# A change to a kernel

A Trainium2 kernel in raw Bass. Each change is traced through the code before it is run; then its result is given, and at the end why.

## The kernel

This version passes the check below. Parts that the changes do not touch are left out, as marked.

~~~python
from contextlib import ExitStack
import concourse.bass as bass
from concourse import mybir
FP32 = mybir.dt.float32
FP16 = mybir.dt.float16
BF16 = mybir.dt.bfloat16
I32 = mybir.dt.int32
I16 = mybir.dt.int16
ALU = mybir.AluOpType
ACT = mybir.ActivationFunctionType
AX = mybir.AxisListType
P = 128
N = 6250
E = 200000
D = 128
F = 64
HEADS = 8
DK = D // HEADS
# ... lines 19 to 21 left out
NB = -(-N // P)
NP = NB * P
NL = N - (NB - 1) * P
T = -(-E // P)
TF = E // P
# ... lines 27 to 30 left out
NW = N // WD
# ... lines 32 to 38 left out
WPP = 5
WT = 3
WE = WT * P
NWT = NW * WT
COVER = ((0, 7), (1, 10), (5, 10))
AT_LO, AT_CODE = 4384, 0
TW = 15
WP = NW // WPP
GT = 4
GE = GT * P
GP = 2 * P
NG = -(-(E // GP + 1 + NB) // 8) * 4
# ... lines 51 to 57 stand in the diff
OWN = 10
KT = TF // P
STEPS = [(KT * P, TF - KT * P)] + [(g * P + a, n) for g in range(KT) for a, n in ((0, 43), (43, 43), (86, 42))]
CH = 391
NCH = 4
TC = CH * NCH
BK = 50
WORDS = 8
GRAPH = sum(-(-n // WORDS) * WORDS for n in (TC, 2 * TC, RR * SG * REC))
LATE = 11 * D
CONV = (3 * NALL + 1, 6, 16, 4, 6 * NALL, 512, 3 * NB, REC) + 8 * (P,) + (P // 2, P // 2)
SMALL = sum(-(-n // WORDS) * WORDS for n in CONV)
# ... lines 70 to 76 left out
class Chain:
    def __init__(self, engine, sem, base=0):
        self.engine, self.sem, self.n, self.base = engine, sem, 0, base
    def link(self, ins):
        ins.then_inc(self.sem, 1)
        self.n += 1
        self.engine.wait_ge(self.sem, self.base + self.n)
        return ins
def column(of):
    return of.rearrange("(p c) -> p c", c=1)
class Kernel:
# ... lines 88 to 91 left out
    def sem(self, name):
        if name not in self.sems:
            self.sems[name] = self.stack.enter_context(self.nc.semaphore(name))
        return self.sems[name]
    def sb(self, name, shape, dt, stack=None):
        return (stack or self.stack).enter_context(self.nc.sbuf_tensor(name, shape, dt))
def build(nc, io, out, upto=9):
# ... lines 99 to 113 stand in the diff
        k.vecs = k.sb("vecs", [P, 4], FP32)
        k.thr = k.sb("thr", [P, WPP], FP32)
        k.wlo, k.wcode = (of[:, at:at + NWT].bitcast(FP16).rearrange("p (g j c o) -> p g j c o", j=WPP, c=WT, o=2)
                          for of, at in ((k.deg, AT_LO), (k.h, AT_CODE)))
        k.iota, k.identb = k.sb("iota_b", [P, P], BF16), k.sb("identb", [P, P], BF16)
        with ExitStack() as graph:
            k.pos = k.sb("pos", [P, TC], I32, graph)
            k.dl = k.sb("dl", [P, TC, 2], I32, graph)
            k.recs = k.sb("recs", [P, RR, SG, REC], FP32, graph)
            k.wqkv, k.bqkv = k.sb("wqkv", [P, 3, D], FP32, graph), k.sb("bqkv", [P, 4, D], FP32, graph)
            k.we = k.sb("we", [P, 2, D], FP32, graph)
            k.wo, k.bo = k.sb("wo", [P, D], FP32, graph), k.sb("bo", [P, D], FP32, graph)
            k.ticks, k.par = k.sb("ticks", [P, 3 * NALL + 1], FP32, graph), k.sb("par", [P, 6], FP32, graph)
            k.sc, k.isc = k.sb("sc", [P, 16], FP32, graph), k.sb("isc", [P, 4], I32, graph)
# ... lines 128 to 134 left out
            pool_prep, dve_prep, pe_prep, act_prep, sp_prep = prepare(k)
            pool_adj, dve_adj, pe_adj, act_adj, sp_adj = adjacency(k)
            dve_conv, pe_conv, act_conv, sp_conv = convolve(k)
        with ExitStack() as late:
# ... lines 139 to 145 stand in the diff
                dve_proj, pe_proj, act_proj, sp_proj = project(k, attention)
                pool_att, dve_att, pe_att, act_att, sp_att = attend(k)
        with ExitStack() as last:
            k.sb("attention_rest", [P, GRAPH + LATE + SMALL], FP32, last)
            dve_fin, pe_fin, act_fin, sp_fin = finish(k, out)
        with nc.Block() as block:
            @block.gpsimd
            def _(g):
# ... lines 154 to 157 left out
            def _(sp):
# ... lines 159 to 165 left out
            def _(pe):
# ... lines 167 to 173 left out
            def _(act):
# ... lines 175 to 181 left out
            def _(v):
# ... lines 183 to 189 left out
def prepare(k):
    nc = k.nc
    with ExitStack() as s:
        sb = lambda name, shape, dt: k.sb(name, shape, dt, s)
        src_n, dst_n = (sb(n, [P, TC], I32) for n in ("src_n", "dst_n"))
        i1 = sb("i1", [P, TC], I32)
        heads = k.h[:, NWT:NWT + TF].bitcast(I32)
# ... lines 197 to 204 left out
        at = sb("begins", [P, 4, WPP], FP32)
        ati = sb("ati", [P, 2, WPP], I32)
        below = sb("below", [P, WPP], FP32)
        found = sb("found", [P, 12], FP32)
# ... lines 209 to 222 left out
        zero = sb("zero", [P, TC], FP32)
# ... lines 224 to 227 left out
        gf = zero[0:1, 0:NPR + 1]
        tpl = k.deg[:, 0:TPL * REC].rearrange("p (k c) -> p k c", c=REC)
        io = k.io
        sem = k.sem
        got_s = sem("edges_s_loaded")
        got_n, consts = sem("edges_n_loaded"), sem("a_consts")
        TEMPLATE, COUNTING, ALL = 1, 2, 3
# ... lines 235 to 240 left out
        sums = sem("prep_sums")
# ... lines 242 to 246 left out
        PS = k.ps
# ... lines 248 to 250 left out
        def sp_prep(sp):
            sp.wait_ge(made, TAILS)
            sp.dma_start(src_n[:, 0:TF], io["src_cols"]).then_inc(got_s, 16)
            sp.dma_start(src_n[0:TE, TF:TF + 1], io["src"][full:E].rearrange("(p c) -> p c", c=1)).then_inc(got_s, 16)
            sp.dma_start(heads[0:WP, :], io["dst_cols"][0:1, :].broadcast_to([WP, TF])).then_inc(heads_loaded, 16)
            runs = lambda of: of[0:KT * P * P].rearrange("(g q p) -> q g p", q=P, p=P)
            into = lambda t: t[:, 0:KT * P].rearrange("q (g p) -> q g p", p=P)
# ... lines 258 to 269 stand in the diff
            nc.gpsimd.memset(zc[:, 49:50], 1.0)
            nc.gpsimd.iota(k.thr[:, :], [[WD, WPP]], base=0, channel_multiplier=WD * WPP, allow_small_or_imprecise_dtypes=True)
            nc.gpsimd.memset(zc[:, 113:114], 1.0).then_inc(consts, 1)
# ... lines 273 to 299 left out
            for j in range(WPP):
                nc.gpsimd.indirect_dma_start(out=rows[0:WP, j, :], out_offset=None, in_=io["dst"][0:full].rearrange("(t p) -> t p", p=P),
                                             in_offset=bass.IndirectOffsetOnAxis(ap=ati[0:WP, 0, j:j + 1], axis=0)).then_inc(rows_loaded, 16)
            g.wait_ge(index_known, 2)
            for of, to in (("src", wsrc), ("dst", wdst)):
                for j in range(WPP):
                    nc.gpsimd.indirect_dma_start(out=to[0:WP, j, :], out_offset=None, in_=io[of].rearrange("(e o) -> e o", o=1),
                                                 in_offset=bass.IndirectOffsetOnAxis(ap=ati[0:WP, 1, j:j + 1], axis=0)).then_inc(rows_loaded, 16)
        def dve_prep(v):
            ch = Chain(v, sem("a_dve_chain"))
# ... lines 310 to 335 left out
            R = 113
# ... lines 337 to 358 left out
            V.tensor_copy(ati[0:WP, 0, :], at[0:WP, 0, :]).then_inc(index_known, 1)
# ... lines 360 to 375 left out
            for j in range(WPP):
                L(V.tensor_scalar(junk[j % 2][0:WP, 0:P], rowf[0:WP, j, :], k.thr[0:WP, j:j + 1], None, ALU.is_lt, ALU.add,
                                  accum_out=at[0:WP, 1, j:j + 1]))
            L(V.scalar_tensor_tensor(at[0:WP, 2, :], at[0:WP, 0, :], float(P), at[0:WP, 1, :], ALU.mult, ALU.add))
            L(V.tensor_scalar(at[0:WP, 2, :], at[0:WP, 2, :], float(E - WE), None, ALU.min))
            V.tensor_copy(ati[0:WP, 1, :], at[0:WP, 2, :]).then_inc(index_known, 1)
# ... lines 382 to 388 stand in the diff
            v.wait_ge(placed, BK + 1)
            V.tensor_copy(k.pos[:, KT * P:TC], posf[:, KT * P:TC]).then_inc(sem("positions_ready"), 1)
            for x in range(KT // 4):
# ... lines 392 to 402 stand in the diff
            L(V.tensor_single_scalar(flat(codef).bitcast(I32), flat(wsrc), P - 1, ALU.bitwise_and))
            V.tensor_copy(flat(lof), flat(codef).bitcast(I32)).then_inc(halves_made, 1)
            L(V.tensor_single_scalar(flat(wsrc), flat(wsrc), 7, ALU.arith_shift_right))
# ... lines 406 to 418 left out
            V.tensor_reduce(found[0:WP, 9:10], found[0:WP, 6:6 + WT], AX.X, ALU.add).then_inc(made, 1)
            V.tensor_tensor(flat(codef), flat(codef), flat(wdst).bitcast(FP32), ALU.add).then_inc(halves_made, 1)
            for j in range(WPP):
                v.wait_ge(turned, WPP + j + 1)
# ... lines 423 to 433 stand in the diff
            nc.scalar.activation(sel[:, :, :], selc[:, :].rearrange("p (b o) -> p b o", o=1).broadcast_to([P, BK, P]), ACT.Copy).then_inc(sel_ready, 1)
            act.wait_ge(made, HEADS_F)
            for j in range(WPP):
                if j >= 2:
                    act.wait_ge(heads_counted, j - 1)
                nc.scalar.activation(junk[j % 2][0:WP, :], headf[0:WP, :], ACT.Sign, bias=below[0:WP, j:j + 1],
                                     accum_out=at[0:WP, 0, j:j + 1]).then_inc(heads_counted, 1)
            act.wait_ge(sums, GE_SUMMED)
            for j in range(WPP):
                act.wait_ge(turned, j + 1)
                nc.scalar.activation(k.wlo[:, :, j, :, :].rearrange("p g c o -> p c g o"), twice(PS, j), ACT.Copy).then_inc(taken, 1)
        def pe_prep(pe):
            pe.wait_ge(consts, COUNTING)
            pe.sem_inc(eqf_a, MS)
            pe.sem_inc(placed, 1)
            pe.sem_inc(ranked, 2)
            def count(b, slot, first=False):
# ... lines 451 to 484 left out
            for x in range(KT // 4):
                for y in range(4):
                    last = nc.tensor.transpose(PS[:, 4 + x, y * P:(y + 1) * P], posf[:, (4 * x + y) * P:(4 * x + y + 1) * P], k.ident[:, :])
                last.then_inc(sums, 1)
# ... lines 489 to 491 left out
            last.then_inc(sums, 1)
            def turn(of, n, j):
                for c in range(WT):
                    last = nc.tensor.transpose(PS[:, 4 + j % 4, c * WP:(c + 1) * WP], of[0:WP, j, c * P:(c + 1) * P], k.ident[0:WP, 0:WP])
                last.then_inc(turned, 1)
# ... lines 497 to 503 left out
            nc.tensor.matmul(PS[0:32, 3, 0:1], allones[0:WP, :], found[0:WP, 9:10], start=True, stop=True).then_inc(sums, 1)
        return pool_prep, dve_prep, pe_prep, act_prep, sp_prep
def adjacency(k):
    nc, sem, PS, io = k.nc, k.sem, k.ps, k.io
    DVE, PE, ACTE, SPE = mybir.EngineType.DVE, mybir.EngineType.PE, mybir.EngineType.Activation, mybir.EngineType.SP
    SL = 4
    PUT = 4
    STEP, TAKEN = 4, 6
# ... lines 512 to 518 stand in the diff
        onesq = k.onesq
        def block(q):
            return blk[:, 1 - q, :].rearrange("p (h d) -> p h d", h=NB)
        tail = blk[:, 1, 0:NB * BT]
        used = {"deg": 0, "h": AT_CODE + NWT}
        ends = {"deg": AT_LO, "h": NB * MW}
        def of(name, n):
            at, all_ = used[name], {"deg": k.deg, "h": k.h}[name]
# ... lines 527 to 543 left out
        consts = sem("b_consts")
        ready, done = sem("window_onehots"), sem("window_products")
# ... lines 546 to 555 left out
        src_c, dst_c, i1 = (tmp(TC).bitcast(I32) for _ in range(3))
        tmn, tmx, most, least, hf, df, wf = (tmp(TC) for _ in range(7))
        nat = tmp(22 * P).bitcast(I32)[0:71, :]
        nat_t = tmp(TE).bitcast(I32)[0:1, :]
        mm = tmp(2 * 22)[0:71, :].rearrange("p (r c) -> p r c", r=2)
# ... lines 561 to 575 left out
        def pool_adj(g):
# ... lines 577 to 581 left out
            nc.gpsimd.iota(wbase[:, :], [[1, NW]], base=0, channel_multiplier=0,
                           allow_small_or_imprecise_dtypes=True).then_inc(consts, 1)
# ... lines 584 to 589 left out
        def dve_adj(v):
# ... lines 591 to 594 left out
            v.wait_ge(sem("form_known"), 1)
# ... lines 596 to 601 left out
            def five(f, q):
# ... lines 603 to 608 left out
                for c, (least, end) in enumerate(COVER):
                    wide = (end - least) * HC
                    to = ohc[q][:, begin[c]:begin[c] + WPP * wide].rearrange("p (t x) -> p t x", t=WPP)
# ... lines 612 to 701 left out
            pe.wait_ge(sem("form_known"), 1)
# ... lines 703 to 771 left out
            act.wait_ge(sem("form_known"), 1)
# ... lines 773 to 825 left out
            sp.wait_ge(sem("form_known"), 1)
# ... lines 827 to 880 left out
    of = k.io["edge_attr_64"]
# ... lines 882 to 889 left out
    nc, sem = k.nc, k.sem
    G = nc.gpsimd
    loaded = [sem(f"rec_loaded{q}") for q in range(RR)]
    sent = [sem(f"rec_sent{q}") for q in range(RR)]
    copied = sem("rec_copied")
    total = [sum(n for s, (_, n) in enumerate(STEPS) if s % RR == q) for q in range(RR)]
# ... lines 896 to 928 left out
    G.indirect_dma_start(out=k.rec_d, out_offset=bass.IndirectOffsetOnAxis(ap=k.pos[0:TE, TF:TF + 1], axis=0),
                         in_=k.rec_tail[0:TE, :], in_offset=None).then_inc(sent[0], 16)
# ... lines 931 to 933 left out
    g.sem_inc(sem("records_placed"), 1)
def convolve(k):
    nc, sem, PS, io = k.nc, k.sem, k.ps, k.io
    with ExitStack() as s:
        sb = lambda name, shape, dt: k.sb(name, shape, dt, s)
# ... lines 939 to 942 left out
        ticks, par, sc, isc, stats, scr, dcol = k.ticks, k.par, k.sc, k.isc, k.stats, k.scr, k.dcol
# ... lines 944 to 953 left out
        loaded_w, loaded_x, consts = sem("c_weights_loaded"), [sem(f"x_t_loaded{c}") for c in range(4)], sem("c_consts")
# ... lines 955 to 960 left out
        u_ready, m_ready, hi_done, split = sem("u_ready"), sem("m_ready"), sem("m_hi"), sem("m_split")
# ... lines 962 to 970 left out
            def load(g, b, width, tail):
                for c in range(UN):
                    sp.wait_ge(a_free, g * UN + c + 1)
                    if tail:
                        src = k.a_d[1][0, :, c * UH * width:(c + 1) * UH * width]
                    else:
                        src = k.a_d[0][bass.ds(b, 1), :, c * UH * width:(c + 1) * UH * width].rearrange("b p c -> (b p) c")
                    sp.dma_start(adj[:, c, 0:UH * width], src).then_inc(a_loaded[c], 16)
# ... lines 979 to 1238 left out
BATCHES = [(t, min(4, NB - t)) for t in range(0, NB, 4)]
def normalise(k, v, ch, V, mv, rooted_sem, root_sem, x1):
    L = ch.link
# ... lines 1242 to 1245 left out
def project(k, stack):
    nc, sem, PS, io = k.nc, k.sem, k.ps, k.io
    if True:
        sb = lambda name, shape, dt: k.sb(name, shape, dt, stack)
        xin, wqkv, bqkv = k.xin, k.wqkv, k.bqkv
# ... lines 1251 to 1254 left out
        loaded, late, convolved = sem("x_loaded"), sem("late_weights"), sem("convolved")
# ... lines 1256 to 1301 left out
        def act_proj(act):
            A = nc.scalar
# ... lines 1304 to 1312 left out
            def evacuate(n):
                t, m = BATCHES[n]
                act.wait_ge(x1_turned, n + 1)
                A.activation(x1t[:, t * P:(t + m) * P], PS[:, 2 + n % 2, 0:m * P], ACT.Copy).then_inc(x1t_ready, 1)
# ... lines 1317 to 1323 left out
        def dve_proj(v):
            V = nc.vector
            ch = Chain(v, sem("d_dve_chain"))
# ... lines 1327 to 1347 left out
            def scales(g):
# ... lines 1349 to 1351 left out
                V.scalar_tensor_tensor(mv[:, a:e, 3], mv[:, a:e, 0], -1.0, mv[:, a:e, 2], ALU.mult, ALU.mult).then_inc(scaled, 1)
            v.wait_ge(late, LATE_ALL)
# ... lines 1354 to 1356 left out
            def bias(x):
# ... lines 1358 to 1363 left out
                V.tensor_tensor(kvs[:, n % 2, t % 4:t % 4 + m, :], PS[:, 4 + t % 4:4 + t % 4 + m, D:3 * D], spread(bkv, m), ALU.add).then_inc(biased, 1)
# ... lines 1365 to 1376 left out
            to_root(2, last)
            bias(2 * len(GROUPS[2]))
            scales(2)
# ... lines 1380 to 1505 stand in the diff
            whole = NB * MW // P * P
            A.activation(k.h[:, 0:whole].rearrange("p (a c) -> p a c", c=P),
                         k.ident[:, :].rearrange("p (a c) -> p a c", a=1).broadcast_to([P, whole // P, P]), ACT.Copy, scale=0.0)
# ... lines 1509 to 1572 stand in the diff
    with ExitStack() as s:
        sb = lambda name, shape, dt: k.sb(name, shape, dt, s)
        wo, bo = k.wo, k.bo
# ... lines 1576 to 1583 left out
        def sp_fin(sp):
            full = len(BATCHES) - 1
            for n, (t, m) in enumerate(BATCHES):
# ... lines 1587 to 1589 left out
                else:
                    sp.dma_start(out[t * P:N, :], x1[0:NL, t, :]).then_inc(stored, 16)
            sp.wait_ge(stored, 16 * len(BATCHES))
# ... lines 1593 to 1618 left out
        def dve_fin(v):
            V = nc.vector
            ch = k.links
# ... lines 1622 to 1624 left out
            def weigh(n):
                t, m = BATCHES[n]
                if n >= 2:
                    v.wait_ge(turned, n - 1)
                for x in range(m):
                    last = V.tensor_tensor(o[:, n % 2, x, :].rearrange("p (h d) -> p h d", d=DK), acc[:, t + x, 0:D].rearrange("p (h d) -> p h d", d=DK),
                                           inv[:, t + x, :].rearrange("p (h o) -> p h o", o=1).broadcast_to([P, HEADS, DK]), ALU.mult)
                last.then_inc(ready, 1)
# ... lines 1633 to 1659 left out
def kernel(**inputs):
# ... lines 1661 to 1670 left out
    for n, a in given.items():
        arrays[f"in_{n}"] = a
        io[n] = nc.dram_tensor(f"in_{n}", a.shape, _mybir.dt.from_np(a.dtype), kind="ExternalInput").ap()
# ... lines 1674 to 1677 left out
~~~

## The check

Each version is built for the chip and then run in the instruction-level simulator with its race detector on. The run must end, and the outputs must be finite and agree with the reference within bounds. A version can fail by a data race, a semaphore race, a deadlock, NaN or inf, wrong values, a read of memory that it has not written, or a refusal by the build. The simulator fills memory that was never written with NaN and refuses most reads of bytes that still belong to an earlier tile. The race detector takes semaphore waits and drains, with what follows from them, as order. Queue order serves between TensorE's matmuls and transposes, except in the row-tile case below; on another engine it does not order a compute instruction's write after an earlier compute instruction's read, whatever the distance. It also counts as data races, when nothing orders them, two engines on one PSUM bank and 32-partition quadrant, reads included; two matmuls from different row tiles of one tiling mode into one bank and quadrant; and two Pool instructions in which different Q7 cores both read or both write the same 16 partitions, the cores being counted from each operand's start partition. A wait on an engine's compute instruction covers its earlier compute instructions. Most reads of SBUF or PSUM bytes last written under another tensor's name are refused, padding included.

## Change 1, to the kernel above

~~~diff
--- before.py
+++ after.py
@@ -51,7 +51,16 @@
 NPR = 2 * NG
 REC = 68
 RD, RL = F, F + 1
-TPL = 13
+TPL = 16
+SPARE = 2
+QR = 4
+LOOPS = NG // QR + SPARE
+LEAD = 8
+PAIRS = 2 * QR * LOOPS
+Q_AT = LEAD + PAIRS + 8
+LONG_AT, GATHER_AT, WINDOW_AT, SHIFT_AT, ENDS_AT = Q_AT + 1, Q_AT + 2, Q_AT + 3, Q_AT + 4, Q_AT + 8
+WC3 = 3
+REACH = WC3 * P
 MW = D + HEADS
 RR = 2
 SG = 44
@@ -99,15 +108,15 @@
     k = Kernel(nc, io)
     with k.stack:
         dram = lambda name, shape, dt: nc.dram_tensor(name, shape, dt).ap()
-        k.rec_d = dram("records", (NG * GE, REC), FP32)
+        k.rec_d = dram("records", (QR * LOOPS * GE, REC), FP32)
         k.a_d = [dram("adj_full", (NBLK, P, NB * BD), FP16), dram("adj_tail", (1, P, NB * BT), FP16)]
         k.deg_d = dram("degrees", (NP,), FP32)
         k.root_d = dram("inverse_roots", (NP,), FP32)
         k.tmm_d = dram("tile_range", (2, TC), FP32)
         k.wtab_d = dram("window_table", (WP * TW,), I32)
-        k.kv_d = dram("kv_table", (NP, 2 * D), FP32)
+        k.kv_d = dram("kv_table", (NP + REACH, 2 * D), FP32)
         k.ps = k.stack.enter_context(nc.psum_tensor("ps", [P, 8, 512], FP32))
-        k.gb = k.sb("gb", [1, LEAD + NPR + 12], I32)
+        k.gb = k.sb("gb", [1, ENDS_AT], I32)
         k.ident = k.sb("ident", [P, P], FP32)
         k.deg = k.sb("deg", [P, NP], FP32)
         k.h = k.sb("h", [P, NB * MW], FP32)
@@ -139,7 +148,13 @@
             k.rec = k.sb("rec", [P, 4, GT, REC], FP32, late)
             k.kv = k.sb("kv", [P, 4, GT, 2 * D], FP32, late)
             k.ohf, k.msg = k.sb("ohf", [P, 4, GT, P], FP32, late), k.sb("msg", [P, 4, GT, MW], FP32, late)
-            k.sb("graph_rest", [P, GRAPH + LATE + SMALL - 4 * GT * (REC + 2 * D + P + MW)], FP32, late)
+            HOT = 2 * WC3 * P
+            k.hot = k.sb("hot", [P, 2, WC3, P], FP32, late)
+            k.reld, k.rowno, k.dcol2 = k.sb("relative", [P, P], FP32, late), k.sb("row_numbers", [P, 8], FP32, late), k.sb("dst_cols", [P, 8], FP32, late)
+            k.sb("graph_rest", [P, GRAPH - 4 * GT * (REC + 2 * D + P + MW) - HOT - P - 16 + LATE], FP32, late)
+            k.kvw = k.sb("kv_windows", [P, 2, WC3, 2 * D], FP32, late)
+            k.starts = k.sb("window_starts", [1, 2 * LOOPS + 4], I32, late)
+            k.sb("small_rest", [P, SMALL - 2 * WC3 * 2 * D - 2 * LOOPS - 4], FP32, late)
             k.xin = k.sb("x_rows", [P, NB, D], FP32, late)
             with ExitStack() as attention:
                 k.qn = k.sb("qn", [P, NB, D], FP32, attention)
@@ -258,12 +273,15 @@
             sp.dma_start(into(dst_n), runs(io["dst"])).then_inc(got_n, 16)
             sp.dma_start(dst_n[:, KT * P:TF], io["dst_cols"][:, KT * P:TF]).then_inc(got_n, 16)
             sp.dma_start(dst_n[0:TE, TF:TF + 1], io["dst"][full:E].rearrange("(p c) -> p c", c=1)).then_inc(got_n, 16)
+            sp.wait_ge(consts, ALL)
+            sp.dma_start(k.kv_d[NP:NP + REACH, :].rearrange("(c p) f -> p c f", p=P),
+                         zero[:, 0:WC3 * 2 * D].rearrange("p (c f) -> p c f", c=WC3)).then_inc(sem("kv_tail_cleared"), 16)
             sp.wait_ge(made, SOURCE_BLOCKS)
             sp.dma_start(into(src_n), runs(io["src"])).then_inc(got_n, 16)
         def pool_prep(g):
             ch = Chain(g, poolch)
             ch.link(nc.gpsimd.memset(tpl, 0.0))
-            nc.gpsimd.memset(tpl[:, :, RL:RL + 1], -1.0).then_inc(consts, 1)
+            nc.gpsimd.memset(tpl[:, :, RL:RL + 1].bitcast(BF16), -1.0).then_inc(consts, 1)
             ch.link(nc.gpsimd.memset(zc[:], 0.0))
             nc.gpsimd.iota(bcol[:, :], [[1, BK + 4]], base=0, channel_multiplier=0, allow_small_or_imprecise_dtypes=True)
             nc.gpsimd.iota(bcol_down[:, :], [[-1, BK]], base=BK - 1, channel_multiplier=0, allow_small_or_imprecise_dtypes=True)
@@ -382,7 +400,7 @@
             v.wait_ge(got_n, 64)
             V.tensor_copy(k.dl[:, :, 0], dst_n[:, :])
             L(V.tensor_single_scalar(i1[:, :], src_n[:, :], P - 1, ALU.bitwise_and))
-            L(V.tensor_copy(k.dl[:, :, 1].bitcast(FP32), i1[:, :]))
+            L(V.tensor_copy(k.dl[:, :, 1:2].bitcast(BF16), i1[:, :].rearrange("p (c o) -> p c o", o=1).broadcast_to([P, TC, 2])))
             with v.Fori(4, (BK - 2) // MS) as i:
                 for q in range(MS):
                     place(i * MS + (q + 2), (q + 2) % MS)
@@ -392,11 +410,12 @@
                 v.wait_ge(sums, TURNED + x + 1)
                 V.tensor_copy(k.pos[:, x * 4 * P:(x + 1) * 4 * P], PS[:, 4 + x, :]).then_inc(sem("positions_ready"), 1)
             v.wait_ge(sums, GE_SUMMED)
+            v.wait_ge(sem("kv_tail_cleared"), 16)
             L(V.tensor_scalar(gf[0:1, 0:NPR].rearrange("p (a c) -> p a c", a=2), PS[0:1, 0:2, 0:NG], float(NB - 1), None, ALU.min))
             V.tensor_copy(k.gb[0:1, LEAD:LEAD + NPR], gf[0:1, 0:NPR])
             L(V.tensor_scalar(gf[0:1, NPR:NPR + 1], gf[0:1, NPR:NPR + 1], 0.125, 0.4375, ALU.mult, ALU.add))
             L(V.tensor_scalar(gf[0:1, NPR:NPR + 1], gf[0:1, NPR:NPR + 1], RNE, RNE, ALU.add, ALU.subtract))
-            V.tensor_copy(k.gb[0:1, LEAD + NPR + 8:LEAD + NPR + 9], gf[0:1, NPR:NPR + 1])
+            V.tensor_copy(k.gb[0:1, Q_AT:Q_AT + 1], gf[0:1, NPR:NPR + 1])
             v.wait_ge(rows_loaded, 48 * WPP)
             flat = lambda t: t[0:WP, :, :].rearrange("p j c -> p (j c)")
             wi = lof[:, :, :].rearrange("p j c -> p (j c)").bitcast(I32)
@@ -423,11 +442,12 @@
                 V.tensor_copy(k.wcode[:, :, j, :, :].rearrange("p g c o -> p c g o"), twice(PS, j)).then_inc(taken, 1)
             v.wait_ge(sums, FOUND_SUMMED)
             L(V.tensor_scalar(found[0:1, 10:11], PS[0:1, 3, 0:1], float(E), None, ALU.not_equal))
-            V.tensor_copy(k.gb[0:1, LEAD + NPR + 9:LEAD + NPR + 10], found[0:1, 10:11]).then_inc(sem("form_known"), 1)
+            V.tensor_copy(k.gb[0:1, LONG_AT:LONG_AT + 1], found[0:1, 10:11]).then_inc(sem("form_known"), 1)
         def act_prep(act):
             act.wait_ge(consts, TEMPLATE)
             act.wait_ge(got_s, 32)
-            reps = NG * GE // (P * TPL)
+            reps = QR * LOOPS * GE // (P * TPL)
+            assert reps * P * TPL == QR * LOOPS * GE
             act.dma_start(k.rec_d.rearrange("(p r k) c -> p r (k c)", p=P, k=TPL),
                           tpl.rearrange("p k c -> p (k c)").rearrange("p (o x) -> p o x", o=1).broadcast_to([P, reps, TPL * REC])).then_inc(filled, 16)
             act.wait_ge(consts, ALL)
@@ -512,7 +532,7 @@
     GB = BW // WPP
     BEG, NTH, BEF = 0, WPP, 2 * WPP
     XP = X_PARTS
-    LONG = LEAD + NPR + 9
+    LONG = LONG_AT
     with ExitStack() as s:
         sb = lambda name, shape, dt: k.sb(name, shape, dt, s)
         blk = sb("blk", [P, 2, NB * BD], FP16)
@@ -1380,126 +1400,212 @@
             for x in range(2 * len(GROUPS[2]) + 1, len(pairs)):
                 bias(x)
         return dve_proj, pe_proj, act_proj, sp_proj
-LEAD = 8
 def attend(k):
     nc, sem, PS, io = k.nc, k.sem, k.ps, k.io
-    R, S = 4, 2
+    R, S = QR, 2
     with ExitStack() as s:
         sb = lambda name, shape, dt: k.sb(name, shape, dt, s)
         rec, kv, we, iota, identb = k.rec, k.kv, k.we, k.iota, k.identb
+        hot, reld, rowno, dcol2, kvw = k.hot, k.reld, k.rowno, k.dcol2, k.kvw
         oh, ohf, msg = sb("oh", [P, S, GT, P], BF16), k.ohf, k.msg
         oht = sb("oht", [P, S, GT, P], FP32)
         at = sb("at", [P, S, GT // 2, P], FP32)
         att = sb("att", [P, S, GT, F], FP32)
         kq = sb("kq", [P, S, GT, D], FP32)
-        sc = sb("scores", [P, S, GT * HEADS], FP32)
+        sc = k.xin[:, 0, 0:S * GT * HEADS].rearrange("p (s c) -> p s c", s=S)
         acc = k.h[:, :].rearrange("p (t c) -> p t c", c=MW)
-        T_OH, T_AT = [PS[:, b, 0:256].bitcast(BF16) for b in range(S)], [PS[:, b, 256:512] for b in range(S)]
+        ends = kvw[0:1, :, :, :].rearrange("p t c f -> p (t c f)")
+        word = lambda e: ends[:, e * 4 * LOOPS:(e + 1) * 4 * LOOPS].rearrange("p (i t w) -> p i t w", t=2, w=2)
+        work = lambda n: kq[0:1, 0, n, :].rearrange("p c -> p c")
+        T_OH, T_AT = PS[:, 0, 0:256].bitcast(BF16), PS[:, 0, 256:512]
+        KVB = PS[:, 1, :].rearrange("p (t x c) -> p t x c", t=2, x=2)
+        DIFF = PS[:, 6:8, 2 * MW:2 * MW + P]
         consts, convolved, turned_h = sem("e_consts"), sem("convolved"), sem("h_turned")
         kv_stored = [sem("kv_stored0"), sem("kv_stored1")]
         rl, kl = [sem(f"group_loaded{q}") for q in range(R)], [sem(f"kv_gathered{q}") for q in range(R)]
         names = ("packed", "onehot", "onehot_f", "turned", "evacuated", "queried", "scored", "weighed", "messages", "summed", "added_first", "added", "gated")
         S_ = {n: sem("e_" + n) for n in names}
+        ends_loaded, split_known = sem("tile_ends_loaded"), sem("split_known")
+        windows_loaded, differences, windows_hot, expanded, keys_out = (sem("w_" + n) for n in ("loaded", "differences", "hot", "expanded", "keys_out"))
         AHEAD = 8
         done = lambda eng, n, g: eng.wait_ge(S_[n], g + 1 + AHEAD)
         before = lambda eng, n, g, back: eng.wait_ge(S_[n], g + 1 + AHEAD - back)
         ENG = mybir.EngineType
-        def quads_on(engine):
-            return nc.values_load(k.gb[0:1, LEAD + NPR + 8:LEAD + NPR + 9], engines=(engine,), min_val=E // GE // R, max_val=NG // R)
+        most = NG // R
+        def count_of(engine, at, low, high):
+            return nc.values_load(k.gb[0:1, at:at + 1], engines=(engine,), min_val=low, max_val=high)
+        def in_table(eng, g, shift):
+            return nc.s_assert_within(eng.snap(g + shift), 0, R * LOOPS) if type(g) is not int else g
         def blocks_of(engine, first):
             _, b = nc.values_load_multi_w_load_instructions(
                 k.gb[0:1, bass.ds(first * 2 + LEAD, 2 * R)], engines=(engine,), min_val=0, max_val=NB - 1,
                 skip_runtime_bounds_check_because="the program has clamped them")
             return [b[2 * x:2 * x + 2] for x in range(R)]
-        def steps(eng, engine, ops, *block_ops):
-            assert all(n <= R for _, n in ops)
-            back = {w: n for w, n in ops}
-            block_op = block_ops[0] if block_ops else None
-            quads = quads_on(engine)
-            def one(g0, q, b, exists):
-                for what, n in ops:
+        def steps(eng, engine, ops, of_windows):
+            back = {what: n for what, n, _ in ops}
+            lags = [n for _, n, takes in ops if takes]
+            lag = lags[0] if lags else None
+            if of_windows:
+                base = eng.snap(count_of(engine, GATHER_AT, SPARE, most) * R)
+                shift = eng.snap(count_of(engine, SHIFT_AT, 0, most) * R)
+            else:
+                base, shift = 0, 0
+            def one(g0, x0, q, b, exists):
+                for what, n, takes in ops:
                     if exists(q - n):
-                        args = (g0 + (q - n), (q - n) % R) + ((b(q - n),) if what in block_ops else ())
-                        what(*args)
-            if block_op:
-                first = blocks_of(engine, 0)
+                        what(g0 + (q - n), x0 + (q - n), (q - n) % R, of_windows, *(b(q - n) if takes else ()))
+            if lags:
+                first = blocks_of(engine, in_table(eng, base, shift))
             for q in range(R):
-                one(0, q, (lambda x: first[x]) if block_op else None, lambda x: x >= 0)
-            with eng.Fori(1, quads) as i:
-                g0 = eng.snap(i * R)
-                if block_op:
-                    n = back[block_op]
-                    b = blocks_of(engine, g0 - n)
+                one(base, 0, q, (lambda x: first[x]) if lags else None, lambda x: x >= 0)
+            if not of_windows:
+                eng.wait_ge(split_known, 1)
+            count = count_of(engine, WINDOW_AT, SPARE, most) if of_windows else count_of(engine, GATHER_AT, SPARE, most)
+            with eng.Fori(1, count) as i:
+                x0 = eng.snap(i * R)
+                g0 = eng.snap(base + x0) if of_windows else x0
+                if lags:
+                    b = blocks_of(engine, in_table(eng, g0, shift) - lag)
                 for q in range(R):
-                    one(g0, q, (lambda x: b[x + n]) if block_op else None, lambda x: True)
-            g0 = eng.snap(quads * R)
+                    one(g0, x0, q, (lambda x: b[x + lag]) if lags else None, lambda x: True)
+            x0 = eng.snap(count * R)
+            g0 = eng.snap(base + x0) if of_windows else x0
+            t0 = in_table(eng, g0, shift) if lags else 0
             for q in range(max(back.values())):
-                if block_op and q < back[block_op]:
-                    last = blocks_of(engine, g0 + (q - back[block_op]))
-                one(g0, q, lambda x: last[0], lambda x: x < 0)
+                if lags and q < lag:
+                    last = blocks_of(engine, t0 + (q - lag))
+                one(g0, x0, q, lambda x: last[0], lambda x: x < 0)
         def sp_att(sp):
-            quads = quads_on(ENG.SP)
             sp.wait_ge(sem("records_placed"), 1)
+            heads = k.rec_d.rearrange("(i t p) c -> i t p c", t=R * GT, p=P)
+            for e, row in enumerate((0, P - 1)):
+                sp.dma_start(word(e), heads[:, 2:4, row, RD:RL + 1].rearrange("(o i) t w -> o i t w", o=1).bitcast(FP32)).then_inc(ends_loaded, 16)
             def load(row, q):
-                sp.dma_start(rec[:, q, :, :].rearrange("p (a j) c -> p a (j c)", a=2),
-                             k.rec_d[bass.ds(row, GE), :].rearrange("(a p j) c -> p a (j c)", a=2, j=2)).then_inc(rl[q], 16)
+                if q:
+                    sp.dma_start(rec[:, q, :, :].rearrange("p (a j) c -> p a (j c)", a=2),
+                                 k.rec_d[bass.ds(row, GE), :].rearrange("(a p j) c -> p a (j c)", a=2, j=2)).then_inc(rl[q], 16)
+                else:
+                    sp.dma_start(rec[:, 0, 0:2, :].rearrange("p j c -> p (j c)"),
+                                 k.rec_d[bass.ds(row, GP), :].rearrange("(p j) c -> p (j c)", j=2)).then_inc(rl[0], 16)
+                    sp.dma_start(rec[:, 0, 2:4, :],
+                                 k.rec_d[bass.ds(row + GP, GP), :].rearrange("(t p) c -> p t c", t=2)).then_inc(rl[0], 16)
+            def reload(g, row, q):
+                seen = sp.snap(g + (1 + AHEAD - R))
+                sp.wait_ge(S_["onehot"], seen)
+                sp.wait_ge(S_["packed"], seen)
+                sp.wait_ge(S_["scored"], seen)
+                load(row, q)
             for q in range(R):
                 load(q * GE, q)
-            with sp.Fori(1, quads) as i:
+            sp.wait_ge(split_known, 1)
+            gathered = count_of(ENG.SP, GATHER_AT, SPARE, most)
+            with sp.Fori(1, gathered) as i:
+                g0 = sp.snap(i * R)
                 for q in range(R):
-                    seen, row = sp.snap(i * R + (q + 1 + AHEAD - R)), sp.snap((i * R + q) * GE)
-                    sp.wait_ge(S_["onehot"], seen)
-                    sp.wait_ge(S_["packed"], seen)
-                    sp.wait_ge(S_["scored"], seen)
-                    load(row, q)
+                    reload(g0 + q, sp.snap((g0 + q) * GE), q)
+            base = sp.snap(gathered * R)
+            shift = count_of(ENG.SP, SHIFT_AT, 0, most)
+            windows = count_of(ENG.SP, WINDOW_AT, SPARE, most)
+            sp.wait_ge(kv_stored[0], 16 * ((len(BATCHES) + 1) // 2))
+            sp.wait_ge(kv_stored[1], 16 * (len(BATCHES) // 2))
+            sp.wait_ge(sem("kv_tail_cleared"), 16)
+            with sp.Fori(0, windows) as i:
+                g0 = sp.snap(base + i * R)
+                t0 = nc.s_assert_within(sp.snap(gathered + shift + i), 0, LOOPS - 1)
+                for q in range(R):
+                    reload(g0 + q, sp.snap((t0 * R + q) * GE), q)
+                    if q == 0:
+                        sp.wait_ge(expanded, sp.snap(i * R + AHEAD))
+                        for t in range(2):
+                            start = nc.values_load(k.starts[0:1, bass.ds(t0 * 2 + t, 1)], engines=(ENG.SP,), min_val=0, max_val=N - 1)
+                            sp.dma_start(kvw[:, t, :, :], k.kv_d[bass.ds(start, REACH), :].rearrange("(c p) f -> p c f", p=P)).then_inc(windows_loaded, 16)
         def pool_att(g_):
             G = nc.gpsimd
+            G.iota(rowno[:, 0:WC3], [[P, WC3]], base=0, channel_multiplier=1, allow_small_or_imprecise_dtypes=True).then_inc(sem("row_numbers_made"), 1)
             g_.wait_ge(kv_stored[0], 16 * ((len(BATCHES) + 1) // 2))
             g_.wait_ge(kv_stored[1], 16 * (len(BATCHES) // 2))
             for n in ("messages", "gated"):
                 g_.sem_inc(S_[n], AHEAD)
-            quads = quads_on(ENG.Pool)
-            with g_.Fori(0, quads) as i:
+            def gather(g, q, of_windows):
+                before(g_, "messages", g, R)
+                g_.wait_ge(rl[q], (g if type(g) is int else g - q) * (16 // R) + 16 if q else g * (32 // R) + 32)
+                g_.sem_inc(S_["gated"], 1)
+                if of_windows and q == 0:
+                    g_.sem_inc(kl[q], 16 * 2)
+                for j in range(2 if of_windows and q == 0 else GT):
+                    G.indirect_dma_start(out=kv[:, q, j, :], out_offset=None, in_=k.kv_d,
+                                         in_offset=bass.IndirectOffsetOnAxis(ap=rec[:, q, j, RD:RD + 1].bitcast(I32), axis=0)).then_inc(kl[q], 16)
+            for q in range(R):
+                before(g_, "messages", q, R)
+                g_.wait_ge(rl[q], 16 if q else 32)
+                g_.sem_inc(S_["gated"], 1)
+                for j in range(GT):
+                    G.indirect_dma_start(out=kv[:, q, j, :], out_offset=None, in_=k.kv_d,
+                                         in_offset=bass.IndirectOffsetOnAxis(ap=rec[:, q, j, RD:RD + 1].bitcast(I32), axis=0)).then_inc(kl[q], 16)
+            g_.wait_ge(split_known, 1)
+            gathered = count_of(ENG.Pool, GATHER_AT, SPARE, most)
+            with g_.Fori(1, gathered) as i:
                 for q in range(R):
-                    g = g_.snap(i * R + q)
-                    before(g_, "messages", g, R)
-                    g_.wait_ge(rl[q], 16 * (i + 1))
-                    g_.sem_inc(S_["gated"], 1)
-                    for j in range(GT):
-                        G.indirect_dma_start(out=kv[:, q, j, :], out_offset=None, in_=k.kv_d,
-                                             in_offset=bass.IndirectOffsetOnAxis(ap=rec[:, q, j, RD:RD + 1].bitcast(I32), axis=0)).then_inc(kl[q], 16)
+                    gather(g_.snap(i * R + q), q, False)
+            base = g_.snap(gathered * R)
+            with g_.Fori(0, count_of(ENG.Pool, WINDOW_AT, SPARE, most)) as i:
+                for q in range(R):
+                    gather(g_.snap(base + i * R + q), q, True)
         def pe_att(pe):
             mm = nc.tensor.matmul
             pe.wait_ge(sem("qkv_biased"), (NB + 1) // 2)
             for n in ("turned", "queried", "summed"):
                 pe.sem_inc(S_[n], AHEAD)
-            def turn(g, q):
+            pe.sem_inc(differences, AHEAD)
+            pe.sem_inc(expanded, AHEAD)
+            def turn(g, x, q, of_windows):
                 done(pe, "onehot", g)
                 done(pe, "packed", g)
-                before(pe, "evacuated", g, S)
+                before(pe, "evacuated", g, 1)
                 for j in range(GT):
-                    nc.tensor.transpose(T_OH[q % S][:, j * P:(j + 1) * P], oh[:, q % S, j, :], identb[:, :])
+                    nc.tensor.transpose(T_OH[:, j * P:(j + 1) * P], oh[:, q % S, j, :], identb[:, :])
                 for j in range(GT // 2):
-                    last = nc.tensor.transpose(T_AT[q % S][:, j * P:(j + 1) * P],
+                    last = nc.tensor.transpose(T_AT[:, j * P:(j + 1) * P],
                                                att[:, q % S, 2 * j:2 * j + 2, :].rearrange("p j f -> p (j f)"), k.ident[:, :])
                 last.then_inc(S_["turned"], 1)
-            def query(g, q, b):
+                if of_windows and q == 0:
+                    pe.wait_ge(windows_hot, x + AHEAD)
+                    for t in range(2):
+                        last = mm(DIFF[:, t, :], dcol2[:, t:t + 1].broadcast_to([P, P]), reld[:, :], start=True, stop=True)
+                    last.then_inc(differences, R)
+            def query(g, x, q, of_windows, *b):
                 done(pe, "evacuated", g)
                 before(pe, "scored", g, S)
                 for j in range(GT):
                     mm(PS[:, 2 + q % S, j * P:(j + 1) * P], oht[:, q % S, j, :],
                        k.qn[:, bass.ds(b[j // 2], 1), :].rearrange("p a c -> p (a c)"), start=True, stop=True)
-                for j in range(GT):
-                    last = mm(PS[:, 4 + q % S, j * P:(j + 1) * P], at[:, q % S, j // 2, :], we[:, j % 2, :], start=True, stop=True)
+                pair = we[:, :, :].rearrange("p j c -> p (j c)")
+                if not (of_windows and q == 0):
+                    for a in range(GT // 2):
+                        last = mm(PS[:, 4 + q % S, a * 2 * P:(a + 1) * 2 * P], at[:, q % S, a, :], pair, start=True, stop=True)
+                    last.then_inc(S_["queried"], 1)
+                    return
+                mm(PS[:, 4 + q % S, 0:2 * P], at[:, q % S, 0, :], pair, start=True, stop=True)
+                before(pe, "messages", g, R)
+                pe.wait_ge(windows_loaded, x * (32 // R) + 32)
+                pe.wait_ge(windows_hot, x + R + AHEAD)
+                for t in range(2):
+                    for c in range(WC3):
+                        last = mm(KVB[:, t, :, :].rearrange("p x c -> p (x c)"), hot[:, t, c, :], kvw[:, t, c, :], start=c == 0, stop=False,
+                                  skip_group_check=True)
+                    if t:
+                        last.then_inc(expanded, R)
+                    last = mm(KVB[:, t, 0, :], at[:, q % S, 1, :], we[:, t, :], start=False, stop=True, skip_group_check=True)
                 last.then_inc(S_["queried"], 1)
-            def sums(g, q):
+            def sums(g, x, q, of_windows):
                 done(pe, "messages", g)
                 done(pe, "onehot_f", g)
                 before(pe, "added", g, S)
                 for j in range(GT):
                     last = mm(PS[:, 6 + q % S, j // 2 * MW:(j // 2 + 1) * MW], ohf[:, q, j, :], msg[:, q, j, :], start=(j % 2 == 0), stop=(j % 2 == 1))
                 last.then_inc(S_["summed"], 1)
-            steps(pe, ENG.PE, ((sums, 4), (turn, 0), (query, 1)), query)
+            for of_windows in (False, True):
+                steps(pe, ENG.PE, ((sums, 4, False), (turn, 0, False), (query, 1, True)), of_windows)
         def act_att(act):
             A = nc.scalar
             act.wait_ge(turned_h, len(BATCHES))
@@ -1509,64 +1615,131 @@
             A.activation(k.h[:, whole:], k.ident[:, 0:NB * MW - whole], ACT.Copy, scale=0.0).then_inc(consts, 1)
             for n in ("packed", "onehot_f", "evacuated", "weighed"):
                 act.sem_inc(S_[n], AHEAD)
-            def pack(g, q):
-                act.wait_ge(rl[q], 16 * ((g - q) // R + 1) if type(g) is int else (g - q) * (16 // R) + 16)
+            act.sem_inc(keys_out, AHEAD)
+            def pack(g, x, q, of_windows):
+                act.wait_ge(rl[q], (g if type(g) is int else g - q) * (16 // R) + 16 if q and type(g) is not int else 16 if q else g * (32 // R) + 32)
                 before(act, "turned", g, S)
+                if of_windows and q == 0:
+                    act.wait_ge(differences, x + AHEAD)
+                    A.activation(dcol2[:, 0:2], rec[:, 0, 2:4, RD].bitcast(I32), ACT.Copy)
                 A.activation(att[:, q % S, :, :], rec[:, q, :, 0:F], ACT.Copy).then_inc(S_["packed"], 1)
-            def evacuate(g, q):
+            def evacuate(g, x, q, of_windows):
                 done(act, "turned", g)
                 before(act, "queried", g, S)
-                A.activation(oht[:, q % S, :, :].rearrange("p j c -> p (j c)"), T_OH[q % S], ACT.Copy)
-                A.activation(at[:, q % S, :, :].rearrange("p j c -> p (j c)"), T_AT[q % S], ACT.Copy).then_inc(S_["evacuated"], 1)
+                A.activation(oht[:, q % S, :, :].rearrange("p j c -> p (j c)"), T_OH, ACT.Copy)
+                A.activation(at[:, q % S, :, :].rearrange("p j c -> p (j c)"), T_AT, ACT.Copy).then_inc(S_["evacuated"], 1)
                 before(act, "summed", g, R)
                 A.activation(ohf[:, q, :, :], oh[:, q % S, :, :], ACT.Copy).then_inc(S_["onehot_f"], 1)
-            def weigh(g, q):
+            def keys(g, x, q, of_windows):
+                if not (of_windows and q == 0):
+                    return
+                done(act, "queried", g)
+                before(act, "scored", g, S)
+                A.activation(kq[:, q % S, 2:4, :], KVB[:, :, 0, :], ACT.Copy).then_inc(keys_out, R)
+            def weigh(g, x, q, of_windows):
                 done(act, "scored", g)
                 before(act, "summed", g, R)
                 A.activation(msg[:, q, :, D:MW], sc[:, q % S, :].rearrange("p (j h) -> p j h", h=HEADS), ACT.Exp,
                              scale=DK ** -0.5).then_inc(S_["weighed"], 1)
-            steps(act, ENG.Activation, ((pack, 0), (evacuate, 1), (weigh, 2)))
+            for of_windows in (False, True):
+                steps(act, ENG.Activation, ((pack, 0, False), (evacuate, 1, False), (keys, 2, False), (weigh, 2, False)), of_windows)
         def dve_att(v):
             V = nc.vector
             chain = sem("e_dve_chain")
             v.wait_ge(consts, 2)
             v.sem_inc(chain, AHEAD)
+            v.sem_inc(windows_hot, AHEAD)
             for n in ("onehot", "scored", "added_first", "added"):
                 v.sem_inc(S_[n], AHEAD)
-            def onehots(g, q):
-                v.wait_ge(rl[q], 16 * (g // R + 1) if type(g) is int else (g - q) * (16 // R) + 16)
+            def split():
+                ch = Chain(v, sem("split_chain"))
+                L = ch.link
+                f = [kq[0:1, n // 2, 2 * (n % 2):2 * (n % 2) + 2, :].rearrange("p j c -> p (j c)")[:, 0:2 * LOOPS].rearrange("p (i t) -> p i t", t=2)
+                     for n in range(4)]
+                one = [sc[0:1, 0, n:n + 1] for n in range(8)]
+                flat = lambda t: t.rearrange("p i t -> p (i t)")
+                V.tensor_copy(reld[:, :], k.ident[:, :])
+                L(V.memset(one[6], 0.0))
+                L(V.tensor_scalar(reld[0:1, :], k.ident[0:1, :], 1.0, None, ALU.subtract))
+                v.wait_ge(ends_loaded, 32)
+                V.tensor_copy(k.starts[0:1, 0:2 * LOOPS].rearrange("p (i t) -> p i t", t=2), word(0)[:, :, :, 0].bitcast(I32))
+                V.tensor_copy(f[0], word(0)[:, :, :, 0].bitcast(I32))
+                V.tensor_copy(f[1], word(1)[:, :, :, 0].bitcast(I32))
+                L(V.tensor_scalar(f[2], word(1)[:, :, :, 1], -0.5, None, ALU.is_lt))
+                L(V.scalar_tensor_tensor(flat(f[1]), flat(f[2]), float(N), flat(f[1]), ALU.mult, ALU.add))
+                L(V.tensor_tensor(flat(f[1]), flat(f[1]), flat(f[0]), ALU.subtract))
+                L(V.tensor_scalar(f[2], word(0)[:, :, :, 1], -0.5, None, ALU.is_gt))
+                L(V.scalar_tensor_tensor(flat(f[3]), flat(f[1]), REACH - 0.5, flat(f[2]), ALU.is_gt, ALU.mult))
+                L(V.tensor_reduce(one[0], flat(f[3]), AX.X, ALU.add))
+                L(V.tensor_single_scalar(one[1], one[0], 0.5, ALU.is_lt))
+                L(V.tensor_copy(one[2], k.gb[0:1, Q_AT:Q_AT + 1]))
+                L(V.tensor_scalar(one[3], one[2], -1.0, float(SPARE), ALU.mult, ALU.add))
+                L(V.tensor_tensor(one[3], one[3], one[1], ALU.mult))
+                L(V.tensor_tensor(one[4], one[3], one[2], ALU.add))
+                V.tensor_copy(k.gb[0:1, GATHER_AT:GATHER_AT + 1], one[4])
+                L(V.tensor_scalar(one[5], one[2], float(2 * SPARE), None, ALU.subtract))
+                L(V.tensor_tensor(one[5], one[5], one[1], ALU.mult))
+                L(V.tensor_scalar(one[5], one[5], float(SPARE), None, ALU.add))
+                V.tensor_copy(k.gb[0:1, WINDOW_AT:WINDOW_AT + 1], one[5])
+                L(V.tensor_scalar(one[6], one[1], -1.0, 1.0, ALU.mult, ALU.add))
+                L(V.tensor_scalar(one[7], one[2], -1.0, float(most), ALU.mult, ALU.add))
+                L(V.tensor_tensor(one[7], one[7], one[6], ALU.mult))
+                V.tensor_copy(k.gb[0:1, SHIFT_AT:SHIFT_AT + 1], one[7]).then_inc(split_known, 1)
+            def onehots(g, x, q, of_windows):
+                v.wait_ge(rl[q], (g - q) * (16 // R) + 16 if q and type(g) is not int else 16 if q else g * (32 // R) + 32)
                 before(v, "turned", g, S)
                 before(v, "onehot_f", g, S)
-                for j in range(GT):
-                    last = V.tensor_scalar(oh[:, q % S, j, :], iota[:, :], rec[:, q, j, RL:RL + 1], None, ALU.is_equal)
-                last.then_inc(S_["onehot"], 1)
-            def score(g, q):
+                V.tensor_tensor(oh[:, q % S, :, :].rearrange("p j (x o) -> p j x o", o=2),
+                                iota[:, :].rearrange("p (j x o) -> p j x o", j=1, o=2).broadcast_to([P, GT, P // 2, 2]),
+                                rec[:, q, :, RL:RL + 1].bitcast(BF16).rearrange("p j (x o) -> p j x o", x=1).broadcast_to([P, GT, P // 2, 2]),
+                                ALU.is_equal).then_inc(S_["onehot"], 1)
+            def compare(g, x, q, of_windows):
+                if not (of_windows and q == 0):
+                    return
+                v.wait_ge(differences, x + R + AHEAD)
+                v.wait_ge(expanded, x + AHEAD)
+                V.tensor_tensor(hot[:, :, :, :], DIFF.rearrange("p t (c e) -> p t c e", c=1).broadcast_to([P, 2, WC3, P]),
+                                rowno[:, 0:WC3].rearrange("p (t c e) -> p t c e", t=1, e=1).broadcast_to([P, 2, WC3, P]),
+                                ALU.is_equal).then_inc(windows_hot, R)
+            def score(g, x, q, of_windows):
                 ch = Chain(v, chain, g * 2 + AHEAD)
                 done(v, "queried", g)
                 v.wait_ge(kl[q], 16 * GT if type(g) is int else (g - q) * (16 * GT // R) + 16 * GT)
-                ch.link(V.tensor_tensor(kq[:, q % S, :, :], kv[:, q, :, 0:D], PS[:, 4 + q % S, :].rearrange("p (j c) -> p j c", c=D), ALU.add))
-                ch.link(V.tensor_tensor(kq[:, q % S, :, :].rearrange("p j c -> p (j c)"), kq[:, q % S, :, :].rearrange("p j c -> p (j c)"),
-                                        PS[:, 2 + q % S, :], ALU.mult))
+                to, e, by = kq[:, q % S, :, :], PS[:, 4 + q % S, :].rearrange("p (j c) -> p j c", c=D), PS[:, 2 + q % S, :].rearrange("p (j c) -> p j c", c=D)
+                if of_windows and q == 0:
+                    ch.link(V.tensor_tensor(to[:, 0:2, :], kv[:, q, 0:2, 0:D], e[:, 0:2, :], ALU.add))
+                    v.wait_ge(keys_out, x + R + AHEAD)
+                else:
+                    ch.link(V.tensor_tensor(to, kv[:, q, :, 0:D], e, ALU.add))
+                ch.link(V.tensor_tensor(to, to, by, ALU.mult))
                 before(v, "weighed", g, S)
                 V.tensor_reduce(sc[:, q % S, :], kq[:, q % S, :, :].rearrange("p j (h d) -> p (j h) d", d=DK), AX.X, ALU.add).then_inc(S_["scored"], 1)
-            def message(g, q):
+            def message(g, x, q, of_windows):
                 done(v, "weighed", g)
-                for j in range(GT):
-                    last = V.tensor_tensor(msg[:, q, j, 0:D].rearrange("p (h d) -> p h d", d=DK),
-                                           kv[:, q, j, D:2 * D].rearrange("p (h d) -> p h d", d=DK),
-                                           msg[:, q, j, D:MW].rearrange("p (h o) -> p h o", o=1).broadcast_to([P, HEADS, DK]), ALU.mult)
-                last.then_inc(S_["messages"], 1)
-            def add_first(g, q, b):
+                def weigh(to, of):
+                    return V.tensor_tensor(to[:, :, 0:D].rearrange("p j (h d) -> p j h d", d=DK), of.rearrange("p j (h d) -> p j h d", d=DK),
+                                           to[:, :, D:MW].rearrange("p j (h o) -> p j h o", o=1).broadcast_to([P, to.shape[1], HEADS, DK]), ALU.mult)
+                if of_windows and q == 0:
+                    weigh(msg[:, q, 0:2, :], kv[:, q, 0:2, D:2 * D])
+                    weigh(msg[:, q, 2:4, :], KVB[:, :, 1, :]).then_inc(S_["messages"], 1)
+                else:
+                    weigh(msg[:, q, :, :], kv[:, q, :, D:2 * D]).then_inc(S_["messages"], 1)
+            def add_first(g, x, q, of_windows, *b):
                 done(v, "summed", g)
                 before(v, "added", g, 1)
                 to = acc[:, bass.ds(b[0], 1), :].rearrange("p a c -> p (a c)")
                 V.tensor_tensor(to, to, PS[:, 6 + q % S, 0:MW], ALU.add).then_inc(S_["added_first"], 1)
-            def add_second(g, q, b):
+            def add_second(g, x, q, of_windows, *b):
                 done(v, "added_first", g)
                 to = acc[:, bass.ds(b[1], 1), :].rearrange("p a c -> p (a c)")
                 V.tensor_tensor(to, to, PS[:, 6 + q % S, MW:2 * MW], ALU.add).then_inc(S_["added"], 1)
-            steps(v, ENG.DVE, ((onehots, 0), (add_first, 4), (score, 2), (add_second, 4), (message, 3)), add_first, add_second)
-            v.wait_ge(S_["added"], v.snap(quads_on(ENG.DVE) * R + AHEAD))
+            split()
+            v.wait_ge(sem("row_numbers_made"), 1)
+            for of_windows in (False, True):
+                steps(v, ENG.DVE, ((onehots, 0, False), (compare, 1, False), (add_first, 4, True), (score, 2, False), (add_second, 4, True),
+                                   (message, 3, False)), of_windows)
+            total = v.snap((count_of(ENG.DVE, GATHER_AT, SPARE, most) + count_of(ENG.DVE, WINDOW_AT, SPARE, most)) * R + AHEAD)
+            v.wait_ge(S_["added"], total)
         return pool_att, dve_att, pe_att, act_att, sp_att
 def finish(k, out):
     nc, sem, PS, io = k.nc, k.sem, k.ps, k.io
~~~

### Trace

1. Hunks in order.
 - Constants: TPL 13→16, SPARE, QR, LOOPS, gb offsets, REACH.
 - build: larger `rec_d`, `kv_d`, `gb`; new late tensors `hot`, `reld`, `rowno`, `dcol2`, `kvw`, `starts`, cut out of `graph_rest` and `small_rest`.
 - sp_prep: zero rows NP..NP+REACH of `kv_d` (`kv_tail_cleared`).
 - pool_prep and dve_prep: local source stored as two BF16 halves; gb indices renamed; a wait on `kv_tail_cleared`.
 - act_prep: reps; adjacency: `LONG`.
 - attend: `sc` moved into `k.xin`; T_OH/T_AT in bank 0 only; KVB in bank 1; DIFF in banks 6 and 7, columns 272:400; a gather phase, then a window phase; semaphores `w_*`, `split_known`, `tile_ends_loaded`.

2. Sizes. E//GP = 781, NB = 49, so NG = ceil(831/8)*4 = 416 and LOOPS = 104+2 = 106. Records: 4*106*512 = 217088 rows; P*TPL = 2048; reps = 106 exactly, so the assert holds. `tpl` takes 16*68 = 1088 columns of `k.deg`, below AT_LO = 4384. `ends` is 2*3*256 = 1536 words and two `word(e)` need 848. Each `f[n]` needs 212 of 256. `kvw` reads up to row 6249+383 = 6632, below 6272+384 = 6656. The late tensors replace filler word for word; `sc` leaves the attention stack. No growth beyond gb.

3. BF16 one-hot. Both halves hold the index 0..127, exact in BF16. Template word is 0xBF80BF80, about -1.004 as FP32, so `is_lt -0.5` is true for padding; valid words are nonnegative. `tensor_tensor` takes two SBUF inputs starting at partition 0. Closed by the `is_equal` of two BF16 views of matching shape [P, GT, 64, 2].

4. Does a new reader meet unwritten bytes? `kvw` row 0 is filled by two DMAs on `ends_loaded`, and `split` waits for 32. `rowno` has `row_numbers_made`, awaited by DVE before the phases. `starts` and gb cells 106-related are written before `split_known`; PE, ACT, Pool, SP and DVE wait for it before loading counts. `reld` is written by DVE in `split`, before `onehot`, which PE awaits. `kv_d` tail: SP waits `kv_tail_cleared`. Closed. Whether `k.xin[:, 0]` is still needed by `finish` lies in left-out lines; nothing is claimed.

5. Window counts. In a window group with q = 0 Pool adds 32 by `sem_inc` and 2*16 by DMA to `kl[0]`, total 64 = 16*GT, what `score` awaits. `rl[0]` gets 32 per quad; waits are `g*8+32`, i.e. 32 for g=0 and 64 for g=4. `windows_loaded` gets 32 per quad; the wait is `x*8+32`. `expanded` goes 8, 12, 16; SP's `i*R + AHEAD` for trip 0 is 8, for trip 1 is 12. These agree.

6. Bank 1 (KVB). PE writes it in `query`, x = 0, 4, ... ACT reads in `keys` after `queried`; DVE reads in `message` after `weighed`, which ACT signals after `keys`. The next write waits `before(pe, "messages", g, R)`. The `start` of t=1 clears bits in bank 1, but t=0 has then had its last matmul, so no sum is lost. Closed. Bank 0: `turn` waits evacuated g-1, so ACT's reads are ordered.

7. Banks 6 and 7 (DIFF). `DIFF = PS[:, 6:8, 272:400]` shares its banks with `sums`, which writes `PS[:, 6 + q % S, 0:272]` and is read by `add_first` and `add_second`. Does TensorE's DIFF write wait for DVE's reads there?
 Take the window loop, trip 1, q = 0, window group x = 4, called g.
 PE program order: sums(g-4), turn(g), query(g-1).
 sums(g-4) has slot 0, bank 6, and ends with `last.then_inc(S_["summed"], 1)`.
 turn(g) then waits: `done(pe, "onehot", g)`, `done(pe, "packed", g)`, `before(pe, "evacuated", g, 1)`, and `pe.wait_ge(windows_hot, x + AHEAD)` = 12, met by compare(x=0) of three steps earlier. Then `mm(DIFF[:, t, :], ...)` writes bank 6 (t=0) and bank 7 (t=1), all 128 partitions.
 DVE program order at the same step: onehots(g), compare (nothing, since slot 3), add_first(g-4), score(g-2), add_second(g-4), message(g-3).
 The wait on `onehot` g covers DVE up to message(g-4) of the preceding step, hence add_second(g-5) on bank 7. It does not cover add_first(g-4) and add_second(g-4), which come after onehots(g) and read `PS[:, 6, 0:MW]` and `PS[:, 6, MW:2*MW]`.

8. Could another wait of turn(g) bring those adds in? `packed` g comes from ACT pack(g), which waits `rl[0]`, `turned` g-2 and `differences` 12 (set by turn(g-4)). `evacuated` g-1 comes from ACT evacuate(g-1), which waits `turned` g-1 and `queried` g-3. ACT items earlier on that queue include weigh(g-3), which awaits scored(g-3), a DVE instruction of step g-1. None reaches an add of g-4. The record load for g needs onehot, packed and scored of g-4 only. So no chain orders them.
 sums(g-4) is what releases both: DVE starts add_first(g-4) on `summed`, while PE goes on to six transposes and the DIFF matmul into the same bank 6. The Trainium skill's PSUM page says a bank shared by two engines collides per bank and quadrant even at disjoint columns, so columns 272:400 against 0:272 are no separation.

9. The opposite direction. compare(x) reads both DIFF banks in DVE step x+1. PE's step x+1 begins with sums(x-3), slot 1, bank 7. Its waits are messages(x-3) (DVE step x, before compare), `onehot_f` x-3 and `added` x-5. None needs compare(x). So a PE write to bank 7 is likewise unordered with DVE's read of bank 7, from x = 4 on. In the first window trip, x = 0, there is no sums(-3); the gather epilogue's adds precede onehots(base) on DVE, so turn(base) is ordered.

10. Is the loop reached? `with eng.Fori(1, count)` with WINDOW_AT at least SPARE = 2 runs at least once in either form: `one[5]` is SPARE when a tile span is too long, else Q - SPARE. So the x = 4 step always happens.

11. Remaining items. `hot` is rewritten only after `expanded` x+8 and read after `windows_hot` x+12; `dcol2` is rewritten after `differences` x+8. `kq` halves 2:4 are written by ACT after scored g-2 and read after `keys_out`. All close. A DIFF rewrite itself follows compare through `windows_hot`.

12. Weighing. Space, shapes and counts close as far as printed, and no wait cycle was found. The standing fault is the DIFF area sharing banks 6 and 7 with the sums, with no wait between PE's DIFF matmul at g and DVE's adds of g-4, nor between sums(x-3) and compare(x). It exists on every input because the window loop always runs. The forecast is a PSUM bank data race in the window phase.

Verdict before the run: it fails with a data race (chance of passing: 14 in 100).

### Result

The version failed with a data race.

~~~text
RaceCondition: Single-core race (core 0)
WRITE(relative) without proper synchronization with prior op READ(recs) that updates rec_sent1 to 12192, but this WRITE only waited on rec_sent1 >= 11600. The prior op is SDMA packets on SWDGE queue 0 (qPoolDynamic) engines 0,1,2,3,4,5,6,7,8,9,10,11,12,13,14,15 (#1539 on engine 0).
Prior Instruction I-4923 :  PL DMACopy out=[dt.float32@records_set:[[68, 217088], [1, 68]]] in=[dt.float32@recs_set+5440:[[5984, 128], [1, 68]], dt.int32@pos_set+1487:[[1564, 128], [1, 1]], R[Pool_last_index_4921]] queue=qPoolDynamic mode=Copy oob_is_err=True cce_op=AluOpType.bypass single_packet=False ant_dge_precooked=False  update:S[rec_sent1]+=16
Current Instruction I-33029 : DVE TensorCopy out=[dt.float32@relative_set:[[128, 128], [1, 128]]] in=[dt.float32@ident_set:[[128, 128], [1, 128]]] 
~~~

## Trying a fix

DVE's first `reld` write in `split` waited on `rec_sent1` only to 11600, while a Pool scatter raising it to 12192 may still read `recs`. Graph words 4696 to 10680 held `recs`; change 1 puts `relative` at 10176 to 10304. Source offset 5440 is slot 1, entry 36; column 1487 is 1451 + 36. Slot 1 ends at 768 * 16 = 12288. `split` writes before `ends_loaded`, its first link to `records_placed`. DVE must wait for that itself, before the copy; SP, ACT and PE writes already follow it. The same missing order stands in banks 6 and 7 (steps 7 and 9): `turn` must wait for the adds of g-4, then hold `sums` until `compare`. That hold goes in `turn`, since the epilogue's `sums` has no further `compare`.

~~~diff
--- before.py
+++ after.py
@@ -1571,7 +1571,9 @@
                 if of_windows and q == 0:
                     pe.wait_ge(windows_hot, x + AHEAD)
+                    before(pe, "added", g, R)
                     for t in range(2):
                         last = mm(DIFF[:, t, :], dcol2[:, t:t + 1].broadcast_to([P, P]), reld[:, :], start=True, stop=True)
                     last.then_inc(differences, R)
+                    pe.wait_ge(windows_hot, x + R + AHEAD)
             def query(g, x, q, of_windows, *b):
                 done(pe, "evacuated", g)
@@ -1659,4 +1661,5 @@
                 one = [sc[0:1, 0, n:n + 1] for n in range(8)]
                 flat = lambda t: t.rearrange("p i t -> p (i t)")
+                v.wait_ge(sem("records_placed"), 1)
                 V.tensor_copy(reld[:, :], k.ident[:, :])
                 L(V.memset(one[6], 0.0))
~~~

`records_placed` likely follows every scatter, so the `relative` write is ordered. Adds of g-4 need only PE work before turn(g), and compare(x) needs turn(x) but not query(x-1); neither new PE wait closes a cycle. At x = 0 the `windows_hot` counts are 8 and 12, both reached. The main risk is a later fault the first race hid, such as the reuse of `k.xin` for `sc` or another left-out reader. Chance of passing: 66 in 100.

The patched version stopped with an error in the simulator.

~~~text
RuntimeError: Attempt to update semaphore #198 kv_gathered0 but it's being used by a software dma
~~~

### A second try, on top of the first

The run shows the first fault gone: the `relative` race is no longer reported, and a later fault that it hid now shows. The simulator refuses an update of `kv_gathered0`, which is `kl[0]`, because a software DMA uses it. Each `G.indirect_dma_start` in the gathers of slot 0 adds 16 to it from the Pool queue, and change 1 added `g_.sem_inc(kl[q], 16 * 2)` for window groups of slot 0. That is its only update by an engine; it pads two DMAs, 32, up to the 64 which `score` awaits. The padding has to go, and `score` needs the real count. A semaphore of its own for these two DMAs does it: window group x brings 32 per trip, so `score` waits for x * 8 + 32. Slots 1 to 3 and the gather phase keep `kl[q]` unchanged.

~~~diff
--- before.py
+++ after.py
@@ -1428,4 +1428,5 @@
         ends_loaded, split_known = sem("tile_ends_loaded"), sem("split_known")
         windows_loaded, differences, windows_hot, expanded, keys_out = (sem("w_" + n) for n in ("loaded", "differences", "hot", "expanded", "keys_out"))
+        window_kv = sem("w_gathered")
         AHEAD = 8
         done = lambda eng, n, g: eng.wait_ge(S_[n], g + 1 + AHEAD)
@@ -1531,9 +1532,8 @@
                 g_.wait_ge(rl[q], (g if type(g) is int else g - q) * (16 // R) + 16 if q else g * (32 // R) + 32)
                 g_.sem_inc(S_["gated"], 1)
-                if of_windows and q == 0:
-                    g_.sem_inc(kl[q], 16 * 2)
-                for j in range(2 if of_windows and q == 0 else GT):
+                apart = of_windows and q == 0
+                for j in range(2 if apart else GT):
                     G.indirect_dma_start(out=kv[:, q, j, :], out_offset=None, in_=k.kv_d,
-                                         in_offset=bass.IndirectOffsetOnAxis(ap=rec[:, q, j, RD:RD + 1].bitcast(I32), axis=0)).then_inc(kl[q], 16)
+                                         in_offset=bass.IndirectOffsetOnAxis(ap=rec[:, q, j, RD:RD + 1].bitcast(I32), axis=0)).then_inc(window_kv if apart else kl[q], 16)
             for q in range(R):
                 before(g_, "messages", q, R)
@@ -1708,5 +1708,8 @@
                 ch = Chain(v, chain, g * 2 + AHEAD)
                 done(v, "queried", g)
-                v.wait_ge(kl[q], 16 * GT if type(g) is int else (g - q) * (16 * GT // R) + 16 * GT)
+                if of_windows and q == 0:
+                    v.wait_ge(window_kv, x * (32 // R) + 32)
+                else:
+                    v.wait_ge(kl[q], 16 * GT if type(g) is int else (g - q) * (16 * GT // R) + 16 * GT)
                 to, e, by = kq[:, q % S, :, :], PS[:, 4 + q % S, :].rearrange("p (j c) -> p j c", c=D), PS[:, 2 + q % S, :].rearrange("p (j c) -> p j c", c=D)
                 if of_windows and q == 0:
~~~

No engine updates `kl` now, so the refusal is gone. `window_kv` reaches 32 at x = 0 and 64 at x = 4, as `score` awaits, and the next pair is issued only after `messages` of g-4, so after the earlier wait. It costs one more semaphore. The window phase has barely run, so a race or NaN there, for instance from `kv_d` rows past N, is still the main risk. Chance of passing: 72 in 100.

The patched version passed the check.

The run confirms that the three edits to waits and the separate `window_kv` together pass; it was not made on a chip. They cure the faults; neither PSUM wait was tested alone. The second wait in `turn` also holds `query(g-1)` until `compare(x)`, which the bank rule does not need, since that query writes neither bank 6 nor bank 7. "SP, ACT and PE writes" is wrong for PE, which cannot write SBUF. That `records_placed` follows every scatter, and that "the window phase has barely run", were guesses.

## Why change 1 failed

In the kernel before the change the bytes of `reld` were filler (`graph_rest`), and SP loads records into `rec` only after `sp.wait_ge(sem("records_placed"), 1)`. The deciding rule is the check's, that semaphore waits and drains, with what follows from them, count as order, together with the Trainium skill's DMA page: a count short of the full one does not show that a DMA has finished. The wait for 11600 is probably the buffer-reuse wait, in left-out lines, and so are the lines just before Pool's signal. A chip could thus scatter overwritten records, if the scatter were late; that timing was not run.

The second fault has another rule, which the simulator's refusal states: an engine may not update a semaphore that a software DMA is using. Before the change nothing printed did so, for every slot had four gathers and the DMAs alone brought the 64. What a chip would do with the mixed updates was not run. Matching totals are not enough; who makes each update counts as well.

The trace in hindsight. The outcome was right, but by another cause than the reported one. Step 4 said of `reld` "before `onehot`, which PE awaits" and "Closed": true of later readers, but it never asked who still read those bytes. Step 3's "about -1.004" is false: 0xBF80BF80 is -(1 + 49024/8388608), about -1.0058; the `-0.5` test stands. Step 5 counted `kl[0]` to 64 rightly, but did not ask whether Pool may add to a semaphore of its software DMAs; the second run refused it. Step 12's "The standing fault is the DIFF area" missed both reported faults, though the PSUM conflict of steps 7 to 9 holds on recount. It was never run to a message, since the first try already ordered it; the patched version keeps `DIFF` in banks 6 and 7 behind those waits.

To carry over. When a change lays a new tensor over bytes that were filler, list the earlier stage's tensor there and find the wait by which the new tensor's first writer learns that every access to the earlier tensor there, reads by DMAs included, has completed. A wait that only freed a buffer for its next reuse leaves the last use uncovered. When it pads a count, also ask who else updates that semaphore.
